# A change to a kernel

A Trainium2 kernel in raw Bass. Each change is traced through the code before it is run; then its result is given, and at the end why.

## The inputs

From the reference program:

~~~python
kernel_name = 'mk_vit_tower_d1_tok_img1024_r4_a5fa00'
~~~

The reference program's inputs, by name, type and shape:

~~~text
x: float32 [32, 3, 96, 96]
L0_tok_W: float32 [256, 768]
L0_tok_b: float32 [256]
L0_tok_pos_embd: float32 [1, 36, 256]
L0_attn_wq: float32 [1024, 256]
L0_attn_wk: float32 [256, 256]
L0_attn_wv: float32 [256, 256]
L0_attn_wo: float32 [256, 1024]
L0_attn_q_norm_w: float32 [64]
L0_attn_k_norm_w: float32 [64]
L0_ffn_w_q: float32 [256, 2048]
L0_ffn_bn_gamma: float32 [2048]
L0_ffn_bn_beta: float32 [2048]
L0_ffn_keys: float32 [8, 64, 2, 128]
L0_ffn_down_embed: float32 [4096, 256]
L0_ffn_up_embed: float32 [4096, 256]
~~~

## The kernel

This version passes the check below. Parts that the changes do not touch are left out, as marked.

~~~python
import concourse.bass as bass
from concourse import mybir
from contextlib import ExitStack
IMAGES = 32
PATCHES = 36
TOK = IMAGES * PATCHES
DIM = 256
FC = DIM // 128
PATCH_DIM = 768
KC = PATCH_DIM // 128
HEADS, KV_HEADS, HD = 16, 4, 64
REP = HEADS // KV_HEADS
QC = HEADS * HD // 128
GIMG = 3
GT = GIMG * PATCHES
NG = -(-IMAGES // GIMG)
PAD_TOK = NG * GT
FH, KD, KEYS, TOPK = 8, 128, 64, 8
NC2 = 2 * FH
EXPERTS = KEYS * KEYS
EC = EXPERTS // 128
NT = TOK // 128
# ... lines 23 to 26 left out
HG = 4
NHG = EC // HG
# ... lines 29 to 31 left out
def vit_block(nc, x_t, tok_w, tok_b, pos, ident_in, bias_in, wq_in, wkv_in, wo_in, qw_in, kw_in,
# ... lines 33 to 39 left out
    AX = mybir.AxisListType
    ds = bass.ds
    ctx = ExitStack()
    with ctx:
        def sb(name, shape, dt, scope=ctx):
            return scope.enter_context(nc.sbuf_tensor(name, shape, dt))
        def sem(name):
            return ctx.enter_context(nc.semaphore(name))
# ... lines 48 to 52 left out
        hT = sb("hT", [128, FC, PAD_TOK], fp32)
        xnT = sb("xnT", [128, FC, TOK], fp32)
        downT = sb("downT", [128, FC, EXPERTS], fp32)
        up = sb("up", [128, EC, DIM], fp32)
        ident = sb("ident", [128, 128], fp32)
# ... lines 58 to 64 left out
        tokw = sb("tokw", [128, KC, DIM], fp32, p1)
        posb = sb("posb", [128, FC, PATCHES], fp32, p1)
        tokb = sb("tokb", [128, FC], fp32, p1)
        wq = sb("wq", [128, FC, HEADS * HD], fp32, p1)
        wkv = sb("wkv", [128, FC, 2 * KV_HEADS * HD], fp32, p1)
# ... lines 70 to 73 left out
        bias = sb("bias", [GT, KV_HEADS, REP, GT], fp32, p1)
        d1 = sb("d1", [128, FC, GT], fp32, p1)
        sq1 = sb("sq1", [128, FC, GT], fp32, p1)
        sqq = sb("sqq", [GT, HEADS + KV_HEADS, HD], fp32, p1)
        msum = sb("msum", [GT, HEADS + KV_HEADS], fp32, p1)
# ... lines 79 to 82 left out
        qT = sb("qT", [128, QC, GT], fp32, p1)
        kT = sb("kT", [128, KV_HEADS // 2, GT], fp32, p1)
        vall = sb("vall", [GT, NG, KV_HEADS * HD], fp32, p1)
        vcur = sb("vcur", [GT, KV_HEADS * HD], fp32, p1)
        sm = sb("sm", [GT, KV_HEADS, REP, GT], fp32, p1)
        nmax = sb("nmax", [GT, KV_HEADS, REP], fp32, p1)
        psums = sb("psums", [GT, HEADS], fp32, p1)
# ... lines 90 to 94 left out
        p2 = ctx
# ... lines 96 to 103 left out
        top_i = sb("top_i", [128, NT, NC2, TOPK], fp32, p2)
# ... lines 105 to 127 left out
        picksT = sb("picksT", [128, 3, 128], fp16, p2)
# ... lines 129 to 136 left out
        sims = sb("sims", [128, 2, NT, KEYS], fp32, p3)
        p3.close()
        onehot_lo = sb("onehot_lo", [128, 128, 128], fp16, p2)
# ... lines 140 to 149 stand in the diff
        const_ready, iota_ready = sem("const_ready"), sem("iota_ready")
        embedded, posb_ready, h_ready = sem("embedded"), sem("posb_ready"), sem("h_ready")
# ... lines 152 to 158 stand in the diff
        biased = [sem(f"biased{g}") for g in range(KV_HEADS)]
        max_ready = [sem(f"max_ready{g}") for g in range(KV_HEADS)]
        exp_ready, pinv_ready, pn_ready, vcur_ready = sem("exp_ready"), sem("pinv_ready"), sem("pn_ready"), sem("vcur_ready")
        pt_ready, pt_copied_act, pt_copied_dve = sem("pt_ready"), sem("pt_copied_act"), sem("pt_copied_dve")
        o_ready, o_copied_act, o_copied_dve = sem("o_ready"), sem("o_copied_act"), sem("o_copied_dve")
        wo_ready, h2_ready = sem("wo_ready"), sem("h2_ready")
# ... lines 165 to 171 left out
        zs_ready, zi_ready, gate_ready, gate16_ready, gate2_ready = (sem(n) for n in ("zs_ready", "zi_ready", "gate_ready", "gate16_ready", "gate2_ready"))
        pickab_ready, mask_ready, masked_ready, key_ready = (sem(n) for n in ("pickab_ready", "mask_ready", "masked_ready", "key_ready"))
        expert_ready, elohi_ready, lohi2_ready = (sem(n) for n in ("expert_ready", "elohi_ready", "lohi2_ready"))
# ... lines 175 to 187 stand in the diff
            sp.dma_start(downT[:], down_in).then_inc(ld_down, 16)
            sp.dma_start(up[:], up_in).then_inc(ld_up, 16)
            sp.dma_start(gamma[:], gamma_in).then_inc(ld_gamma, 16)
# ... lines 191 to 193 left out
            sp.dma_start(wqc[:, 1], ffn_wq[1]).then_inc(ld_wqc[1], 16)
            sp.dma_start(keysT[:], keys_in).then_inc(ld_keys, 16)
            with sp.Fori(1, NC2 // 2) as j:
# ... lines 197 to 207 stand in the diff
            def mean_of_group(g, first=False):
                if not first:
                    pe.wait_ge(d_ready, g)
                    pe.wait_ge(vare_ready, g)
# ... lines 212 to 275 stand in the diff
                        last = mm(ps[:, 2 * b + f, 0:n], tokw[:, k, f * 128:(f + 1) * 128], xT[:, k, t0:t0 + n],
                                  start=k == 0, stop=k == KC - 1)
                        if k == KC - 1:
# ... lines 279 to 281 left out
            pe.wait_ge(ld_ident, 16)
# ... lines 283 to 310 stand in the diff
                    last = mm(ps[:, b, 0:BLK], mean_w[:], hT[:, f, b * BLK:(b + 1) * BLK], start=f == 0, stop=f == FC - 1)
# ... lines 312 to 345 left out
                router_sim(2 * j + 1, 1)
# ... lines 347 to 366 stand in the diff
                pe.wait_ge(gated, t + 1)
                for k in range(NTG):
                    if not (first and k < 4):
                        pe.wait_ge(acts_ready, t * NTG + k - 3)
                    for n in range(TG):
                        tok = k * TG + n
                        last = mm(ps[:, 2 + k % 4, n * EC:(n + 1) * EC], onehot_lo[:, :, tok], gated_hi[:, :, tok],
                                  start=True, stop=True)
                    last.then_inc(gate_mm, 1)
            def up_product(t, first=False):
                pe.wait_ge(acts_ready, (t + 1) * NTG)
                if not first:
                    pe.wait_ge(up_copied, t)
                for c in range(EC):
                    for f in range(FC):
                        last = mm(ps[:, 6 + f, 0:128], up[:, c, f * 128:(f + 1) * 128],
                                  act_h[:, ds(t % 2, 1), c, :].rearrange("p o t -> p (o t)"), start=c == 0, stop=c == EC - 1)
                last.then_inc(up_ready, 1)
# ... lines 385 to 409 stand in the diff
            act.dma_start(posb[:], pos).then_inc(ld_pos, 16)
            act.dma_start(tokb[:], tok_b).then_inc(ld_tokb, 16)
            act.dma_start(ident[:], ident_in).then_inc(ld_ident, 16)
# ... lines 413 to 416 left out
            def square_d(g, first=False):
                act.wait_ge(d_ready, g + 1)
# ... lines 419 to 433 stand in the diff
                  scale=rinv[:, HEADS + KV_HEADS:HEADS + KV_HEADS + 1]).then_inc(v_ready, 1)
# ... lines 435 to 488 stand in the diff
                act.wait_ge(d2_ready, b + 1)
# ... lines 490 to 496 left out
            def affine(c, s, first=False):
                act.wait_ge(bnb_ready, c + 1)
                if not first:
                    act.wait_ge(sim_ready, c - 1)
                for b in range(NB):
                    last = A(qb[:, s, b * BLK:(b + 1) * BLK], ps[:, 3 * s + b, 0:BLK], ACT.Identity,
                             bias=bnb[:, s:s + 1], scale=bna[:, s:s + 1])
                last.then_inc(qb_ready, 1)
            def copy_sim(c, s, first=False):
                act.wait_ge(sim_ready, c + 1)
                if not first:
                    act.wait_ge(topi_ready, c - 1)
                A(sims[:, s, 0:8, :].rearrange("p t k -> p (t k)"), ps[:, 6, :], ACT.Copy)
                A(sims[:, s, 8, :], ps[:, 7, 0:KEYS], ACT.Copy).then_inc(sim_copied, 1)
            affine(0, 0, first=True)
            affine(1, 1, first=True)
# ... lines 513 to 530 stand in the diff
            def copy_picks(t, first=False):
# ... lines 532 to 538 stand in the diff
                    act.wait_ge(sum_ready, t)
# ... lines 540 to 562 stand in the diff
            V = nc.vector
            def centre(g, first=False):
                dve.wait_ge(mean_ready, g + 1)
                if not first:
# ... lines 567 to 618 stand in the diff
                V.tensor_tensor(hT[:, :, ds(g * GT, GT)], hT[:, :, ds(g * GT, GT)],
                                ps[:, 6, 0:FC * GT].rearrange("p (f t) -> p f t", t=GT), ALU.add).then_inc(h2_ready, 1)
# ... lines 621 to 627 left out
            for b, (t0, n) in enumerate(blocks1):
                for f in range(FC):
                    dve.wait_ge(embedded, 2 * b + f + 1)
                    V.tensor_tensor(hT[:, f, t0:t0 + n].rearrange("p (b t) -> p b t", t=PATCHES),
                                    ps[:, 2 * b + f, 0:n].rearrange("p (b t) -> p b t", t=PATCHES),
                                    spread(posb[:, f, :], 1, n // PATCHES), ALU.add).then_inc(h_ready, 1)
            dve.wait_ge(h_ready, FC * len(blocks1))
# ... lines 635 to 669 stand in the diff
            dve.wait_ge(h2_ready, NG)
# ... lines 671 to 674 left out
            for b in range(NB):
                dve.wait_ge(root_ready, b + 1)
                V.reciprocal(root[:, b % 2], root[:, b % 2]).then_inc(rroot_ready, 1)
# ... lines 678 to 684 stand in the diff
                last.then_inc(stats_ready, 1)
                dve.wait_ge(stats_ready, c + 1)
                dve.nop(nofuse=True)
# ... lines 688 to 693 stand in the diff
                V.tensor_scalar(bna[:, s:s + 1], gamma[:, ds(c, 1)], rstd[:, 0:1], None, ALU.mult).then_inc(bna_ready, 1)
                dve.wait_ge(bna_ready, c + 1)
# ... lines 696 to 702 stand in the diff
                dve.nop(nofuse=True)
# ... lines 704 to 709 stand in the diff
                    last = V.max_index(best_i[:, s, t, :], best_s[:, s, t, :], sims[:, s, t, :])
# ... lines 711 to 734 stand in the diff
                for h in range(FH):
                    last = V.max(best[:, h, :], comb[:, h].rearrange("p a b -> p (a b)"))
                last.then_inc(best_ready, 1)
                dve.wait_ge(best_ready, t + 1)
# ... lines 739 to 744 stand in the diff
                dve.wait_ge(pick_ready, t + 1)
# ... lines 746 to 779 left out
            def one_hots(t, first=False):
# ... lines 781 to 794 left out
            def gate_hidden(t):
                dve.wait_ge(gelu_ready, (t + 1) * NHG)
                for k in range(NTG):
                    dve.wait_ge(gate_mm, t * NTG + k + 1)
                    h = act_h[:, ds(t % 2, 1), :, k * TG:(k + 1) * TG].rearrange("p o c t -> p (o c) t")
                    V.scalar_tensor_tensor(h, ps[:, 2 + k % 4, :].rearrange("p (t c) -> p c t", c=EC), 1.0 / GATE_SCALE, h,
# ... lines 801 to 815 stand in the diff
            P = nc.gpsimd
            NQK = HEADS + KV_HEADS + 1
# ... lines 818 to 823 left out
            def normalise_p(g, first=False):
                pool.wait_ge(pinv_ready, g + 1)
                if not first:
                    pool.wait_ge(pt_ready, g)
                P.tensor_tensor(pn[:], sm[:].rearrange("p a b k -> p (a b) k"), spread(pinv[:], 2, GT), ALU.mult).then_inc(pn_ready, 1)
            def current_v(g, first=False):
                pool.wait_ge(v_ready, g + 1)
                if not first:
                    pool.wait_ge(o_ready, g)
                P.tensor_copy(vcur[:], vall[:, ds(g, 1), :].rearrange("p o n -> p (o n)")).then_inc(vcur_ready, 1)
            P.memset(mean_w[:], 1.0 / DIM)
            P.memset(half_neg[:], -0.5)
            P.memset(eps_ln[:], LN_EPS)
            P.memset(hT[:, :, TOK:PAD_TOK], 0.0).then_inc(const_ready, 1)
# ... lines 838 to 851 left out
            def batch_root(c):
                pool.wait_ge(bnv_ready, c + 1)
                P.tensor_tensor(rstd[:], bnv[:], half_neg[:, 0:1], ALU.pow).then_inc(rstd_ready, 1)
            def keep_top(c, s):
                pool.wait_ge(topi_ready, c + 1)
                P.tensor_copy(top_s[:, :, ds(c, 1), :].rearrange("p t o k -> p t (o k)"), best_s[:, s])
# ... lines 858 to 881 stand in the diff
    from concourse import mybir
# ... lines 883 to 891 left out
    hidden = (k > q) | (k < q - 16) | (k // PATCHES != q // PATCHES)
# ... lines 893 to 921 left out
~~~

## The check

Each version is built for the chip and then run in the instruction-level simulator with its race detector on. The run must end, and the outputs must be finite and agree with the reference within bounds. A version can fail by a data race, a semaphore race, a deadlock, NaN or inf, wrong values, a read of memory that it has not written, or a refusal by the build. The simulator fills memory that was never written with NaN and refuses most reads of bytes that still belong to an earlier tile. The race detector takes semaphore waits and drains, with what follows from them, as order. Queue order serves between TensorE's matmuls and transposes, except in the row-tile case below; on another engine it does not order a compute instruction's write after an earlier compute instruction's read, whatever the distance. It also counts as data races, when nothing orders them, two engines on one PSUM bank and 32-partition quadrant, reads included; two matmuls from different row tiles of one tiling mode into one bank and quadrant; and two Pool instructions in which different Q7 cores both read or both write the same 16 partitions, the cores being counted from each operand's start partition. A wait on an engine's compute instruction covers its earlier compute instructions. Most reads of SBUF or PSUM bytes last written under another tensor's name are refused, padding included.

## Change 1, to the kernel above

~~~diff
--- before.py
+++ after.py
@@ -140,10 +140,12 @@
         gated_hi = sb("gated_hi", [128, EC, 128], fp16, p2)
         act_h = sb("act_h", [128, 2, EC, 128], fp32, p2)
         upout = sb("upout", [128, FC, 128], fp32, p2)
-        outs = sb("outs", [128, 2, FC, 128], fp32, p2)
+        outs = sb("outs", [128, FC, 128], fp32, p2)
         ps = ctx.enter_context(nc.psum_tensor("ps", [128, 8, 512], fp32))
+        QK_PARTS = ((1, 0, 8), (2, 8, 8), (3, 16, 4))
         ld_x = [sem(f"ld_x{k}") for k in range(KC)]
-        ld_tokw, ld_pos, ld_tokb, ld_ident, ld_bias = (sem(n) for n in ("ld_tokw", "ld_pos", "ld_tokb", "ld_ident", "ld_bias"))
+        ld_tokw = [sem(f"ld_tokw{k}") for k in range(KC)]
+        ld_pos, ld_tokb, ld_ident, ld_bias = (sem(n) for n in ("ld_pos", "ld_tokb", "ld_ident", "ld_bias"))
         ld_wq, ld_wkv, ld_wo, ld_qw, ld_kw = (sem(n) for n in ("ld_wq", "ld_wkv", "ld_wo", "ld_qw", "ld_kw"))
         ld_gamma, ld_beta, ld_keys, ld_down, ld_up = (sem(n) for n in ("ld_gamma", "ld_beta", "ld_keys", "ld_down", "ld_up"))
         ld_wqc = [sem(f"ld_wqc{s}") for s in range(2)]
@@ -152,7 +154,8 @@
         kscale_ready = sem("kscale_ready")
         mean_ready, d_ready, sq_ready, var_ready = sem("mean_ready"), sem("d_ready"), sem("sq_ready"), sem("var_ready")
         q0_ready, q1_ready, kv_ready = sem("q0_ready"), sem("q1_ready"), sem("kv_ready")
-        sqq_ready, msum_ready, vare_ready = sem("sqq_ready"), sem("msum_ready"), sem("vare_ready")
+        sqq_ready = [sem(f"sqq_ready{n}") for n in range(3)]
+        msum_ready, vare_ready = sem("msum_ready"), sem("vare_ready")
         rmsv_ready, rinv_ready, v_ready, qkn_ready = sem("rmsv_ready"), sem("rinv_ready"), sem("v_ready"), sem("qkn_ready")
         qkt_ready, qkt_copied = sem("qkt_ready"), sem("qkt_copied")
         score_ready = [sem(f"score_ready{g}") for g in range(KV_HEADS)]
@@ -175,13 +178,13 @@
         picks_tr, picks_copied, lot_ready, lo_hot, hi_hot, gated = (sem(n) for n in ("picks_tr", "picks_copied", "lot_ready", "lo_hot", "hi_hot", "gated"))
         down_ready, gelu_ready, gate_mm, acts_ready = (sem(n) for n in ("down_ready", "gelu_ready", "gate_mm", "acts_ready"))
         up_ready, up_copied, sum_ready = sem("up_ready"), sem("up_copied"), sem("sum_ready")
-        stored = [sem(f"stored{s}") for s in range(2)]
+        stored = sem("stored")
         block = ctx.enter_context(nc.Block())
         blocks1 = [(0, 432), (432, 432), (864, 288)]
         @block.sync
         def _(sp):
-            sp.dma_start(tokw[:], tok_w).then_inc(ld_tokw, 16)
             for k in range(KC):
+                sp.dma_start(tokw[:, k, :], tok_w[:, k, :]).then_inc(ld_tokw[k], 16)
                 sp.dma_start(xT[:, k, :], x_t[k]).then_inc(ld_x[k], 16)
             sp.dma_start(bias[:], bias_in).then_inc(ld_bias, 16)
             sp.dma_start(wo[:], wo_in).then_inc(ld_wo, 16)
@@ -197,11 +200,10 @@
                 for s in range(2):
                     sp.wait_ge(fq_ready, 2 * j + s - 1)
                     sp.dma_start(wqc[:, s], ffn_wq[ds(2 * j + s, 1)].rearrange("o p f n -> p (o f) n")).then_inc(ld_wqc[s], 16)
-            for t in range(NT):
+            with sp.Fori(0, NT) as t:
                 sp.wait_ge(sum_ready, t + 1)
-                sp.dma_start(out[:, :, t * 128:(t + 1) * 128], outs[:, t % 2]).then_inc(stored[t % 2], 16)
-            sp.wait_ge(stored[0], 16 * ((NT + 1) // 2))
-            sp.wait_ge(stored[1], 16 * (NT // 2))
+                sp.dma_start(out[:, :, ds(t * 128, 128)], outs[:]).then_inc(stored, 16)
+            sp.wait_ge(stored, 16 * NT)
         @block.tensor
         def _(pe):
             mm = nc.tensor.matmul
@@ -212,64 +214,70 @@
                 for f in range(FC):
                     last = mm(ps[:, 0, 0:GT], mean_w[:], hT[:, f, ds(g * GT, GT)], start=f == 0, stop=f == FC - 1)
                 last.then_inc(mean_ready, 1)
-            def project_group(g, first=False):
+            def variance_of_group(g):
                 pe.wait_ge(sq_ready, g + 1)
                 for f in range(FC):
                     last = mm(ps[0:GT, 0, 256:257], sq1[:, f, :], mean_w[:, 0:1], start=f == 0, stop=f == FC - 1)
                 last.then_inc(var_ready, 1)
-                if not first:
-                    pe.wait_ge(qkt_copied, g)
-                for bank, w, c0, done in ((1, wq, 0, q0_ready), (2, wq, 512, q1_ready), (3, wkv, 0, kv_ready)):
-                    for f in range(FC):
-                        last = mm(ps[0:GT, bank, :], d1[:, f, :], w[:, f, c0:c0 + 512], start=f == 0, stop=f == FC - 1)
-                    last.then_inc(done, 1)
-            def transpose_qk(g):
+            def project(bank, w, c0, done):
+                for f in range(FC):
+                    last = mm(ps[0:GT, bank, :], d1[:, f, :], w[:, f, c0:c0 + 512], start=f == 0, stop=f == FC - 1)
+                last.then_inc(done, 1)
+            def transpose_qk(g, free=None):
                 pe.wait_ge(qkn_ready, g + 1)
-                pe.wait_ge(v_ready, g + 1)
+                if free is not None:
+                    pe.wait_ge(o_copied_act, free)
+                    pe.wait_ge(o_copied_dve, free)
                 flat = qkn[:].rearrange("p h d -> p (h d)")
                 for c in range(QC + KV_HEADS // 2):
-                    last = nc.tensor.transpose(ps[:, 1 + c // 4, (c % 4) * GT:(c % 4 + 1) * GT],
+                    last = nc.tensor.transpose(ps[:, (4, 5, 7)[c // 4], (c % 4) * GT:(c % 4 + 1) * GT],
                                                flat[:, c * 128:(c + 1) * 128], ident[0:GT, 0:GT])
                 last.then_inc(qkt_ready, 1)
-            def score_group(g, free):
+            def score_group(g, free=None):
                 pe.wait_ge(qkt_copied, g + 1)
-                if free is not None:
-                    pe.wait_ge(h2_ready, free)
-                for kv in range(KV_HEADS):
+                for kv in (0, 1, 3, 2):
+                    if kv == 2 and free is not None:
+                        pe.wait_ge(h2_ready, free)
                     r0 = 64 * (kv % 2)
                     for i in range(REP):
                         h = kv + KV_HEADS * i
                         last = mm(ps[0:GT, 4 + kv, i * GT:(i + 1) * GT], qT[r0:r0 + 64, h // 2, :],
                                   kT[r0:r0 + 64, kv // 2, :], start=True, stop=True)
                     last.then_inc(score_ready[kv], 1)
-            def attend_group(g, next_scores=True):
+            def transpose_p(g, next_scores=True):
                 pe.wait_ge(pn_ready, g + 1)
-                if next_scores:
-                    pe.wait_ge(biased[KV_HEADS - 1], g + 2)
-                else:
+                if not next_scores:
+                    pe.wait_ge(o_copied_act, g)
+                    pe.wait_ge(o_copied_dve, g)
                     pe.wait_ge(h2_ready, g)
-                for kv in range(KV_HEADS):
+                for kv in (0, 1, 3, 2):
+                    if next_scores:
+                        pe.wait_ge(biased[kv], g + 2)
                     for i in range(REP):
                         last = nc.tensor.transpose(ps[0:GT, 4 + kv, i * GT:(i + 1) * GT], pn[:, REP * kv + i, :],
                                                    ident[0:GT, 0:GT])
-                last.then_inc(pt_ready, 1)
+                    last.then_inc(pt_ready, 1)
+            def attend_group(g):
                 pe.wait_ge(vcur_ready, g + 1)
                 pe.wait_ge(pt_copied_act, g + 1)
-                pe.wait_ge(pt_copied_dve, g + 1)
                 for kv in range(KV_HEADS):
+                    if kv == 2:
+                        pe.wait_ge(pt_copied_dve, g + 1)
                     r0 = 64 * (kv % 2)
                     last = mm(ps[r0:r0 + 64, 4 + kv // 2, 0:REP * GT], vcur[:, kv * HD:(kv + 1) * HD],
                               pT[:, kv].rearrange("p i q -> p (i q)"), start=True, stop=True)
-                last.then_inc(o_ready, 1)
+                    if kv % 2:
+                        last.then_inc(o_ready, 1)
                 pe.wait_ge(o_copied_act, g + 1)
-                pe.wait_ge(o_copied_dve, g + 1)
                 for f in range(FC):
-                    for c in range(QC):
+                    for n, c in enumerate((0, 2, 4, 6, 1, 3, 5, 7)):
+                        if f == 0 and n == 4:
+                            pe.wait_ge(o_copied_dve, g + 1)
                         last = mm(ps[:, 6, f * GT:(f + 1) * GT], wo[:, c, f * 128:(f + 1) * 128], oT[:, c, :],
-                                  start=c == 0, stop=c == QC - 1)
+                                  start=n == 0, stop=n == QC - 1)
                 last.then_inc(wo_ready, 1)
-            pe.wait_ge(ld_tokw, 16)
             for k in range(KC):
+                pe.wait_ge(ld_tokw[k], 16)
                 pe.wait_ge(ld_x[k], 16)
                 for b, (t0, n) in enumerate(blocks1):
                     for f in range(FC):
@@ -283,28 +291,42 @@
             pe.wait_ge(ld_wq, 16)
             pe.wait_ge(ld_wkv, 16)
             mean_of_group(0, first=True)
-            project_group(0, first=True)
+            variance_of_group(0)
+            project(1, wq, 0, q0_ready)
+            project(2, wq, 512, q1_ready)
+            project(3, wkv, 0, kv_ready)
             mean_of_group(1)
             transpose_qk(0)
-            score_group(0, None)
-            project_group(1)
+            variance_of_group(1)
+            project(1, wq, 0, q0_ready)
+            score_group(0)
+            project(2, wq, 512, q1_ready)
+            project(3, wkv, 0, kv_ready)
             mean_of_group(2)
-            transpose_qk(1)
-            pe.wait_ge(biased[KV_HEADS - 1], 1)
-            score_group(1, None)
             pe.wait_ge(ld_wo, 16)
-            with pe.Fori(1, NG - 2) as i:
-                project_group(i + 1)
-                attend_group(i - 1)
-                mean_of_group(i + 2)
-                transpose_qk(i + 1)
-                score_group(i + 1, i)
-            project_group(NG - 1)
-            attend_group(NG - 3)
-            transpose_qk(NG - 1)
-            score_group(NG - 1, NG - 2)
-            attend_group(NG - 2)
-            attend_group(NG - 1, next_scores=False)
+            def attention_step(i, first=False, projections=True, means=True):
+                if first:
+                    for kv in range(KV_HEADS):
+                        pe.wait_ge(biased[kv], 1)
+                transpose_qk(i + 1, None if first else i)
+                if projections:
+                    variance_of_group(i + 2)
+                    project(1, wq, 0, q0_ready)
+                score_group(i + 1, None if first else i)
+                if projections:
+                    project(2, wq, 512, q1_ready)
+                    project(3, wkv, 0, kv_ready)
+                transpose_p(i)
+                if means:
+                    mean_of_group(i + 3)
+                attend_group(i)
+            attention_step(0, first=True)
+            with pe.Fori(1, NG - 3) as i:
+                attention_step(i)
+            attention_step(NG - 3, means=False)
+            attention_step(NG - 2, projections=False, means=False)
+            transpose_p(NG - 1, next_scores=False)
+            attend_group(NG - 1)
             for b in range(NB):
                 pe.wait_ge(h2_ready, NG)
                 for f in range(FC):
@@ -347,20 +369,24 @@
             router_q(NC2 - 1, 1, 16 * (NC2 // 2))
             router_sim(NC2 - 2, 0)
             router_sim(NC2 - 1, 1)
-            def down_product(t, k, first=False):
-                if not first:
-                    pe.wait_ge(gelu_ready, t * NHG + k - 1)
-                for i in range(HG):
-                    c = HG * k + i
-                    for f in range(FC):
-                        last = mm(ps[:, k % 2, i * 128:(i + 1) * 128], downT[:, f, c * 128:(c + 1) * 128],
-                                  xnT[:, f, ds(t * 128, 128)], start=f == 0, stop=f == FC - 1)
-                last.then_inc(down_ready, 1)
-            def transpose_picks(t):
+            def down_products(t, picks=None):
+                for k in range(NHG):
+                    if k == 0 and picks is not None:
+                        pe.wait_ge(picks_copied, picks)
+                    if picks is not None or k > 1:
+                        pe.wait_ge(gelu_ready, t * NHG + k - 1)
+                    for i in range(HG):
+                        c = HG * k + i
+                        for f in range(FC):
+                            last = mm(ps[:, k % 2, i * 128:(i + 1) * 128], downT[:, f, c * 128:(c + 1) * 128],
+                                      xnT[:, f, ds(t * 128, 128)], start=f == 0, stop=f == FC - 1)
+                    last.then_inc(down_ready, 1)
+            def transpose_picks(t, hidden):
+                pe.wait_ge(gelu_ready, hidden * NHG)
                 pe.wait_ge(lohi2_ready, t + 1)
                 pe.wait_ge(gate2_ready, t + 1)
                 for n, a in enumerate((lo2, hi2, gate2)):
-                    last = nc.tensor.transpose(ps[:, 6, n * 128:(n + 1) * 128], a[:].rearrange("p a b -> p (a b)"), ident[:])
+                    last = nc.tensor.transpose(ps[:, 0, n * 128:(n + 1) * 128], a[:].rearrange("p a b -> p (a b)"), ident[:])
                 last.then_inc(picks_tr, 1)
             def gate_matrices(t, first=False):
                 pe.wait_ge(lo_hot, t + 1)
@@ -385,25 +411,23 @@
             pe.wait_ge(ld_down, 16)
             pe.wait_ge(ld_up, 16)
             pe.wait_ge(sim_copied, NC2)
-            for k in range(NHG):
-                down_product(0, k, first=k < 2)
-            transpose_picks(0)
-            def expert_tile(t, first=False, last=False):
-                gate_matrices(t, first)
-                if not last:
-                    for k in range(NHG - 2):
-                        down_product(t + 1, k)
-                    if not first:
-                        pe.wait_ge(up_copied, t)
-                    transpose_picks(t + 1)
-                    for k in range(NHG - 2, NHG):
-                        down_product(t + 1, k)
-                    pe.wait_ge(picks_copied, t + 2)
-                up_product(t, first)
-            expert_tile(0, first=True)
-            with pe.Fori(1, NT - 1) as t:
-                expert_tile(t)
-            expert_tile(NT - 1, last=True)
+            down_products(0)
+            transpose_picks(0, 1)
+            down_products(1, picks=1)
+            gate_matrices(0, first=True)
+            transpose_picks(1, 2)
+            up_product(0, first=True)
+            gate_matrices(1)
+            transpose_picks(2, 2)
+            down_products(2, picks=3)
+            with pe.Fori(2, NT - 1) as t:
+                gate_matrices(t)
+                transpose_picks(t + 1, t + 1)
+                up_product(t - 1)
+                down_products(t + 1, picks=t + 2)
+            gate_matrices(NT - 1)
+            up_product(NT - 2)
+            up_product(NT - 1)
         @block.scalar
         def _(act):
             A = nc.scalar.activation
@@ -419,15 +443,13 @@
                 if not first:
                     act.wait_ge(var_ready, g)
                 A(sq1[:], d1[:], ACT.Square).then_inc(sq_ready, 1)
-            def square_qk(g, first=False):
-                if not first:
-                    act.wait_ge(msum_ready, g)
-                act.wait_ge(q0_ready, g + 1)
-                A(sqq[:, 0:8, :].rearrange("p h d -> p (h d)"), ps[0:GT, 1, :], ACT.Square)
-                act.wait_ge(q1_ready, g + 1)
-                A(sqq[:, 8:16, :].rearrange("p h d -> p (h d)"), ps[0:GT, 2, :], ACT.Square)
-                act.wait_ge(kv_ready, g + 1)
-                A(sqq[:, 16:20, :].rearrange("p h d -> p (h d)"), ps[0:GT, 3, 0:256], ACT.Square).then_inc(sqq_ready, 1)
+            def square_qk(g, part, first=False):
+                bank, h0, n = QK_PARTS[part]
+                if not first:
+                    act.wait_ge(msum_ready, g * 3)
+                act.wait_ge((q0_ready, q1_ready, kv_ready)[part], g + 1)
+                A(sqq[:, h0:h0 + n, :].rearrange("p h d -> p (h d)"), ps[0:GT, bank, 0:n * HD],
+                  ACT.Square).then_inc(sqq_ready[part], 1)
             def copy_v(g):
                 act.wait_ge(rinv_ready, g + 1)
                 A(vall[:, ds(g, 1), :].rearrange("p o n -> p (o n)"), ps[0:GT, 3, 256:512], ACT.Copy,
@@ -435,54 +457,63 @@
             def copy_qk(g, first=False):
                 act.wait_ge(qkt_ready, g + 1)
                 if not first:
-                    act.wait_ge(score_ready[KV_HEADS - 1], g)
+                    act.wait_ge(score_ready[2], g)
                 for n in range(2):
-                    A(qT[:, 4 * n:4 * n + 4, :], ps[:, 1 + n, 0:4 * GT].rearrange("p (c t) -> p c t", t=GT), ACT.Copy)
-                A(kT[:], ps[:, 3, 0:2 * GT].rearrange("p (c t) -> p c t", t=GT), ACT.Copy,
+                    A(qT[:, 4 * n:4 * n + 4, :], ps[:, 4 + n, 0:4 * GT].rearrange("p (c t) -> p c t", t=GT), ACT.Copy)
+                A(kT[:], ps[:, 7, 0:2 * GT].rearrange("p (c t) -> p c t", t=GT), ACT.Copy,
                   scale=kscale[:, 0:1]).then_inc(qkt_copied, 1)
-            def exps(g):
-                for kv in range(KV_HEADS):
-                    act.wait_ge(max_ready[kv], g + 1)
-                    for i in range(REP):
-                        last = A(sm[:, kv, i, :], sm[:, kv, i, :], ACT.Exp, bias=nmax[:, kv, i:i + 1],
-                                 accum_out=psums[:, REP * kv + i:REP * kv + i + 1])
+            def exps(g, kv):
+                act.wait_ge(max_ready[kv], g + 1)
+                for i in range(REP):
+                    last = A(sm[:, kv, i, :], sm[:, kv, i, :], ACT.Exp, bias=nmax[:, kv, i:i + 1],
+                             accum_out=psums[:, REP * kv + i:REP * kv + i + 1])
                 last.then_inc(exp_ready, 1)
             def copy_pt(g):
-                act.wait_ge(pt_ready, g + 1)
+                act.wait_ge(pt_ready, g * KV_HEADS + 2)
                 for kv in range(2):
                     last = A(pT[:, kv].rearrange("p i q -> p (i q)"), ps[0:GT, 4 + kv, 0:REP * GT], ACT.Copy)
                 last.then_inc(pt_copied_act, 1)
             def copy_o(g):
-                act.wait_ge(o_ready, g + 1)
+                act.wait_ge(o_ready, g * 2 + 1)
                 A(oT[:, 0:QC:2, :], ps[:, 4, 0:REP * GT].rearrange("p (c t) -> p c t", t=GT), ACT.Copy).then_inc(o_copied_act, 1)
             act.wait_ge(kscale_ready, 1)
             square_d(0, first=True)
-            square_qk(0, first=True)
+            for part in range(3):
+                square_qk(0, part, first=True)
+            square_d(1)
             copy_v(0)
-            square_d(1)
             copy_qk(0, first=True)
-            exps(0)
-            square_qk(1)
+            square_qk(1, 0)
+            exps(0, 0)
+            exps(0, 1)
+            square_qk(1, 1)
+            exps(0, 3)
+            square_qk(1, 2)
+            exps(0, 2)
+            square_d(2)
             copy_v(1)
-            square_d(2)
-            copy_qk(1)
-            with act.Fori(1, NG - 2) as i:
-                exps(i)
-                square_qk(i + 1)
-                copy_pt(i - 1)
-                copy_v(i + 1)
-                copy_o(i - 1)
-                square_d(i + 2)
+            def attention_step(i, projections=True, means=True):
                 copy_qk(i + 1)
-            exps(NG - 2)
-            square_qk(NG - 1)
-            copy_pt(NG - 3)
-            copy_v(NG - 1)
-            copy_o(NG - 3)
-            copy_qk(NG - 1)
-            exps(NG - 1)
-            copy_pt(NG - 2)
-            copy_o(NG - 2)
+                if projections:
+                    square_qk(i + 2, 0)
+                exps(i + 1, 0)
+                exps(i + 1, 1)
+                if projections:
+                    square_qk(i + 2, 1)
+                exps(i + 1, 3)
+                if projections:
+                    square_qk(i + 2, 2)
+                copy_pt(i)
+                exps(i + 1, 2)
+                if means:
+                    square_d(i + 3)
+                copy_o(i)
+                if projections:
+                    copy_v(i + 2)
+            with act.Fori(0, NG - 3) as i:
+                attention_step(i)
+            attention_step(NG - 3, means=False)
+            attention_step(NG - 2, projections=False, means=False)
             copy_pt(NG - 1)
             copy_o(NG - 1)
             for b in range(NB):
@@ -513,18 +544,19 @@
             copy_sim(0, 0, first=True)
             affine(2, 0)
             copy_sim(1, 1, first=True)
-            with act.Fori(1, NC2 // 2 - 1) as j:
+            affine(3, 1)
+            with act.Fori(2, NC2 // 2) as j:
+                copy_sim(2 * j - 2, 0)
+                affine(2 * j, 0)
+                copy_sim(2 * j - 1, 1)
                 affine(2 * j + 1, 1)
-                copy_sim(2 * j, 0)
-                affine(2 * j + 2, 0)
-                copy_sim(2 * j + 1, 1)
-            affine(NC2 - 1, 1)
             copy_sim(NC2 - 2, 0)
             copy_sim(NC2 - 1, 1)
-            def gelu(t, k):
-                act.wait_ge(down_ready, t * NHG + k + 1)
-                A(act_h[:, ds(t % 2, 1), HG * k:HG * (k + 1), :].rearrange("p o c t -> p (o c t)"), ps[:, k % 2, :],
-                  ACT.Gelu_apprx_tanh).then_inc(gelu_ready, 1)
+            def gelus(t):
+                for k in range(NHG):
+                    act.wait_ge(down_ready, t * NHG + k + 1)
+                    A(act_h[:, ds(t % 2, 1), HG * k:HG * (k + 1), :].rearrange("p o c t -> p (o c t)"), ps[:, k % 2, :],
+                      ACT.Gelu_apprx_tanh).then_inc(gelu_ready, 1)
             def exp_gates(t):
                 act.wait_ge(dif_ready, t + 1)
                 A(ex[:], dif[:], ACT.Exp).then_inc(ex_ready, 1)
@@ -532,7 +564,7 @@
                 act.wait_ge(picks_tr, t + 1)
                 if not first:
                     act.wait_ge(gated, t)
-                A(picksT[:].rearrange("p n t -> p (n t)"), ps[:, 6, 0:384], ACT.Copy).then_inc(picks_copied, 1)
+                A(picksT[:].rearrange("p n t -> p (n t)"), ps[:, 0, 0:384], ACT.Copy).then_inc(picks_copied, 1)
             def copy_up(t, first=False):
                 act.wait_ge(up_ready, t + 1)
                 if not first:
@@ -540,23 +572,26 @@
                 for f in range(FC):
                     last = A(upout[:, f, :], ps[:, 6 + f, 0:128], ACT.Copy)
                 last.then_inc(up_copied, 1)
-            def expert_tile(t, first=False):
-                for k in range(3):
-                    gelu(t + 1, k)
-                exp_gates(t + 1)
-                for k in range(3, NHG - 2):
-                    gelu(t + 1, k)
+            exp_gates(0)
+            gelus(0)
+            exp_gates(1)
+            copy_picks(0, first=True)
+            gelus(1)
+            copy_picks(1)
+            copy_up(0, first=True)
+            exp_gates(2)
+            copy_picks(2)
+            exp_gates(3)
+            gelus(2)
+            with act.Fori(2, NT - 2) as t:
                 copy_picks(t + 1)
-                for k in range(NHG - 2, NHG):
-                    gelu(t + 1, k)
-                copy_up(t, first)
-            exp_gates(0)
-            for k in range(NHG):
-                gelu(0, k)
-            copy_picks(0, first=True)
-            expert_tile(0, first=True)
-            with act.Fori(1, NT - 1) as t:
-                expert_tile(t)
+                exp_gates(t + 2)
+                copy_up(t - 1)
+                gelus(t + 1)
+            copy_picks(NT - 1)
+            copy_up(NT - 3)
+            gelus(NT - 1)
+            copy_up(NT - 2)
             copy_up(NT - 1)
         @block.vector
         def _(dve):
@@ -567,52 +602,49 @@
                     dve.wait_ge(kv_ready, g)
                     dve.wait_ge(sq_ready, g)
                 V.tensor_tensor(d1[:], hT[:, :, ds(g * GT, GT)], spread(ps[:, 0, 0:GT], 1, FC), ALU.subtract).then_inc(d_ready, 1)
-            def rms_sums(g, first=False):
+            def layer_norm_variance(g, first=False):
                 dve.wait_ge(var_ready, g + 1)
                 if not first:
                     dve.wait_ge(rinv_ready, g)
                 V.tensor_scalar(rmsv[:, HEADS + KV_HEADS:], ps[0:GT, 0, 256:257], LN_EPS, None, ALU.add)
                 V.tensor_scalar(vare[:], ps[0:GT, 0, 256:257], LN_EPS, RMS_EPS, ALU.add, ALU.mult).then_inc(vare_ready, 1)
-                dve.wait_ge(sqq_ready, g + 1)
-                V.reduce_sum(msum[:], sqq[:], AX.X).then_inc(msum_ready, 1)
-                dve.wait_ge(msum_ready, g + 1)
+            def rms_sums(g, part):
+                _, h0, n = QK_PARTS[part]
+                dve.wait_ge(sqq_ready[part], g + 1)
+                V.reduce_sum(msum[:, h0:h0 + n], sqq[:, h0:h0 + n, :], AX.X).then_inc(msum_ready, 1)
+            def rms_values(g):
+                dve.wait_ge(msum_ready, g * 3 + 3)
                 dve.wait_ge(vare_ready, g + 1)
                 V.tensor_scalar(rmsv[:, 0:HEADS + KV_HEADS], msum[:], 1.0 / HD, vare[:, 0:1], ALU.mult, ALU.add).then_inc(rmsv_ready, 1)
             def normalise_qk(g, first=False):
                 dve.wait_ge(rinv_ready, g + 1)
                 if not first:
                     dve.wait_ge(qkt_ready, g)
-                for bank, h0, n in ((1, 0, 8), (2, 8, 8), (3, 16, 4)):
+                for bank, h0, n in QK_PARTS:
                     if bank == 3:
                         dve.wait_ge(v_ready, g + 1)
                     last = V.tensor_tensor(qkn[:, h0:h0 + n, :], ps[0:GT, bank, 0:n * HD].rearrange("p (h d) -> p h d", d=HD),
                                            spread(rinv[:, h0:h0 + n], 2, HD), ALU.mult)
                 last.then_inc(qkn_ready, 1)
-            def bias_scores(g, first=False):
-                if not first:
+            def add_bias(g, kv, first=False):
+                if kv == 0 and not first:
                     dve.wait_ge(pn_ready, g)
-                def add_bias(kv):
-                    dve.wait_ge(score_ready[kv], g + 1)
-                    V.tensor_tensor(sm[:, kv].rearrange("p i k -> p (i k)"), ps[0:GT, 4 + kv, 0:REP * GT],
-                                    bias[:, kv].rearrange("p i k -> p (i k)"), ALU.add).then_inc(biased[kv], 1)
-                def neg_max(kv):
-                    dve.wait_ge(biased[kv], g + 1)
-                    V.reduce_max(nmax[:, kv, :], sm[:, kv], AX.X, negate=True).then_inc(max_ready[kv], 1)
-                add_bias(0)
-                for kv in range(1, KV_HEADS):
-                    add_bias(kv)
-                    neg_max(kv - 1)
-                neg_max(KV_HEADS - 1)
+                dve.wait_ge(score_ready[kv], g + 1)
+                V.tensor_tensor(sm[:, kv].rearrange("p i k -> p (i k)"), ps[0:GT, 4 + kv, 0:REP * GT],
+                                bias[:, kv].rearrange("p i k -> p (i k)"), ALU.add).then_inc(biased[kv], 1)
+            def neg_max(g, kv):
+                dve.wait_ge(biased[kv], g + 1)
+                V.reduce_max(nmax[:, kv, :], sm[:, kv], AX.X, negate=True).then_inc(max_ready[kv], 1)
             def invert_sums(g):
-                dve.wait_ge(exp_ready, g + 1)
+                dve.wait_ge(exp_ready, (g + 1) * KV_HEADS)
                 V.reciprocal(pinv[:], psums[:]).then_inc(pinv_ready, 1)
             def copy_pt(g):
-                dve.wait_ge(pt_ready, g + 1)
+                dve.wait_ge(pt_ready, (g + 1) * KV_HEADS)
                 for kv in range(2, KV_HEADS):
                     last = V.tensor_copy(pT[:, kv].rearrange("p i q -> p (i q)"), ps[0:GT, 4 + kv, 0:REP * GT])
                 last.then_inc(pt_copied_dve, 1)
             def copy_o(g):
-                dve.wait_ge(o_ready, g + 1)
+                dve.wait_ge(o_ready, (g + 1) * 2)
                 V.tensor_copy(oT[:, 1:QC:2, :], ps[:, 5, 0:REP * GT].rearrange("p (c t) -> p c t", t=GT)).then_inc(o_copied_dve, 1)
             def residual(g):
                 dve.wait_ge(wo_ready, g + 1)
@@ -635,35 +667,47 @@
             dve.wait_ge(const_ready, 1)
             dve.wait_ge(ld_bias, 16)
             centre(0, first=True)
-            rms_sums(0, first=True)
+            layer_norm_variance(0, first=True)
+            for part in range(3):
+                rms_sums(0, part)
+            rms_values(0)
+            centre(1)
             normalise_qk(0, first=True)
-            centre(1)
-            bias_scores(0, first=True)
-            rms_sums(1)
+            def softmax_step(g, first=False, projections=True):
+                if projections:
+                    layer_norm_variance(g + 1)
+                add_bias(g, 0, first)
+                if projections:
+                    rms_sums(g + 1, 0)
+                add_bias(g, 1, first)
+                neg_max(g, 0)
+                add_bias(g, 3, first)
+                neg_max(g, 1)
+                add_bias(g, 2, first)
+                neg_max(g, 3)
+                neg_max(g, 2)
+                if projections:
+                    rms_sums(g + 1, 1)
+                    rms_sums(g + 1, 2)
+                    rms_values(g + 1)
+            softmax_step(0, first=True)
+            centre(2)
             invert_sums(0)
             normalise_qk(1)
-            centre(2)
-            bias_scores(1)
-            with dve.Fori(1, NG - 2) as i:
-                rms_sums(i + 1)
-                invert_sums(i)
-                copy_pt(i - 1)
-                normalise_qk(i + 1)
-                copy_o(i - 1)
-                residual(i - 1)
-                centre(i + 2)
-                bias_scores(i + 1)
-            rms_sums(NG - 1)
-            invert_sums(NG - 2)
-            copy_pt(NG - 3)
-            normalise_qk(NG - 1)
-            copy_o(NG - 3)
-            residual(NG - 3)
-            bias_scores(NG - 1)
-            copy_pt(NG - 2)
-            invert_sums(NG - 1)
-            copy_o(NG - 2)
-            residual(NG - 2)
+            def attention_step(i, projections=True, means=True):
+                softmax_step(i + 1, projections=projections)
+                copy_pt(i)
+                if means:
+                    centre(i + 3)
+                invert_sums(i + 1)
+                copy_o(i)
+                if projections:
+                    normalise_qk(i + 2)
+                residual(i)
+            with dve.Fori(0, NG - 3) as i:
+                attention_step(i)
+            attention_step(NG - 3, means=False)
+            attention_step(NG - 2, projections=False, means=False)
             copy_pt(NG - 1)
             copy_o(NG - 1)
             residual(NG - 1)
@@ -678,7 +722,7 @@
                 dve.wait_ge(rroot_ready, b + 1)
                 V.tensor_tensor(xnT[:, :, b * BLK:(b + 1) * BLK], xnT[:, :, b * BLK:(b + 1) * BLK],
                                 spread(root[:, b % 2], 1, FC), ALU.mult).then_inc(xn_ready, 1)
-            def batch_norm(c, s, first=False):
+            def batch_variance(c, s):
                 dve.wait_ge(fq_ready, c + 1)
                 for b in range(NB):
                     last = V.bn_stats(stats[:, b, :], ps[:, 3 * s + b, 0:BLK])
@@ -688,6 +732,7 @@
                 V.bn_aggr(mv[:], stats[:].rearrange("p b n -> p (b n)")).then_inc(mv_ready, 1)
                 dve.wait_ge(mv_ready, c + 1)
                 V.tensor_scalar(bnv[:], mv[:, 1:2], LN_EPS, None, ALU.add).then_inc(bnv_ready, 1)
+            def batch_scale(c, s, first=False):
                 dve.wait_ge(rstd_ready, c + 1)
                 if not first:
                     dve.wait_ge(qb_ready, c - 1)
@@ -696,7 +741,7 @@
                 V.tensor_scalar(bnm[:], mv[:, 0:1], bna[:, s:s + 1], None, ALU.mult).then_inc(bnm_ready, 1)
                 dve.wait_ge(bnm_ready, c + 1)
                 V.tensor_scalar(bnb[:, s:s + 1], beta[:, ds(c, 1)], bnm[:, 0:1], None, ALU.subtract).then_inc(bnb_ready, 1)
-            def top_keys(c, s, first=False):
+            def top_values(c, s, first=False):
                 dve.wait_ge(sim_copied, c + 1)
                 if not first:
                     dve.wait_ge(top_kept, c - 1)
@@ -704,6 +749,7 @@
                 for t in range(NT):
                     last = V.max(best_s[:, s, t, :], sims[:, s, t, :])
                 last.then_inc(tops_ready, 1)
+            def top_places(c, s):
                 dve.wait_ge(tops_ready, c + 1)
                 dve.nop(nofuse=True)
                 for t in range(NT):
@@ -711,24 +757,25 @@
                 last.then_inc(topi_ready, 1)
             dve.wait_ge(ld_gamma, 16)
             dve.wait_ge(ld_beta, 16)
-            batch_norm(0, 0, first=True)
-            batch_norm(1, 1, first=True)
-            top_keys(0, 0, first=True)
-            batch_norm(2, 0)
-            top_keys(1, 1, first=True)
-            with dve.Fori(1, NC2 // 2 - 1) as j:
-                batch_norm(2 * j + 1, 1)
-                top_keys(2 * j, 0)
-                batch_norm(2 * j + 2, 0)
-                top_keys(2 * j + 1, 1)
-            batch_norm(NC2 - 1, 1)
-            top_keys(NC2 - 2, 0)
-            top_keys(NC2 - 1, 1)
-            def choose(t, first=False):
+            for c in range(2):
+                batch_variance(c, c)
+                batch_scale(c, c, first=True)
+            def router_step(c, s, first=False):
+                batch_variance(c, s)
+                top_values(c - 2, s, first)
+                batch_scale(c, s)
+                top_places(c - 2, s)
+            router_step(2, 0, first=True)
+            router_step(3, 1, first=True)
+            with dve.Fori(2, NC2 // 2) as j:
+                router_step(2 * j, 0)
+                router_step(2 * j + 1, 1)
+            for s in range(2):
+                top_values(NC2 - 2 + s, s)
+                top_places(NC2 - 2 + s, s)
+            def best_scores(t, first=False):
                 sx = top_s[:, ds(t, 1), 0:FH, :].rearrange("p o h k -> p (o h) k")
                 sy = top_s[:, ds(t, 1), FH:NC2, :].rearrange("p o h k -> p (o h) k")
-                ix = top_i[:, ds(t, 1), 0:FH, :].rearrange("p o h k -> p (o h) k")
-                iy = top_i[:, ds(t, 1), FH:NC2, :].rearrange("p o h k -> p (o h) k")
                 V.tensor_tensor(comb[:], spread(sx, 3, TOPK), spread(sy, 2, TOPK), ALU.add).then_inc(comb_ready, 1)
                 dve.wait_ge(comb_ready, t + 1)
                 dve.nop(nofuse=True)
@@ -739,6 +786,9 @@
                 if not first:
                     dve.wait_ge(ex_ready, t)
                 V.tensor_tensor(dif[:], best[:], best[:, :, 0:1].broadcast_to([128, FH, TOPK]), ALU.subtract).then_inc(dif_ready, 1)
+            def choose(t, first=False):
+                ix = top_i[:, ds(t, 1), 0:FH, :].rearrange("p o h k -> p (o h) k")
+                iy = top_i[:, ds(t, 1), FH:NC2, :].rearrange("p o h k -> p (o h) k")
                 for h in range(FH):
                     last = V.max_index(pick[:, h, :], best[:, h, :], comb[:, h].rearrange("p a b -> p (a b)"))
                 last.then_inc(pick_ready, 1)
@@ -801,15 +851,20 @@
                                            ALU.mult, ALU.mult).then_inc(acts_ready, 1)
             dve.wait_ge(top_kept, NC2)
             dve.wait_ge(iota_ready, 1)
+            best_scores(0, first=True)
             choose(0, first=True)
+            best_scores(1)
             one_hots(0, first=True)
-            gate_hidden(0)
             choose(1)
-            one_hots(1)
-            with dve.Fori(1, NT - 1) as t:
+            def expert_step(t):
                 gate_hidden(t)
-                choose(t + 1)
+                best_scores(t + 2)
                 one_hots(t + 1)
+                choose(t + 2)
+            with dve.Fori(0, NT - 2) as t:
+                expert_step(t)
+            gate_hidden(NT - 2)
+            one_hots(NT - 1)
             gate_hidden(NT - 1)
         @block.gpsimd
         def _(pool):
@@ -858,24 +913,21 @@
                 P.tensor_copy(top_i[:, :, ds(c, 1), :].rearrange("p t o k -> p t (o k)"), best_i[:, s]).then_inc(top_kept, 1)
             batch_root(0)
             batch_root(1)
-            keep_top(0, 0)
-            batch_root(2)
-            keep_top(1, 1)
-            with pool.Fori(1, NC2 // 2 - 1) as j:
+            with pool.Fori(1, NC2 // 2) as j:
+                batch_root(2 * j)
+                keep_top(2 * j - 2, 0)
                 batch_root(2 * j + 1)
-                keep_top(2 * j, 0)
-                batch_root(2 * j + 2)
-                keep_top(2 * j + 1, 1)
-            batch_root(NC2 - 1)
+                keep_top(2 * j - 1, 1)
             keep_top(NC2 - 2, 0)
             keep_top(NC2 - 1, 1)
-            def final_sum(t, s, wait_store):
+            def final_sum(t, first=False):
                 pool.wait_ge(up_copied, t + 1)
-                if wait_store is not None:
-                    pool.wait_ge(stored[s], wait_store)
-                P.tensor_tensor(outs[:, s], upout[:], hT[:, :, ds(t * 128, 128)], ALU.add).then_inc(sum_ready, 1)
-            for t in range(NT):
-                final_sum(t, t % 2, 16 * (t // 2) if t >= 2 else None)
+                if not first:
+                    pool.wait_ge(stored, t * 16)
+                P.tensor_tensor(outs[:], upout[:], hT[:, :, ds(t * 128, 128)], ALU.add).then_inc(sum_ready, 1)
+            final_sum(0, first=True)
+            with pool.Fori(1, NT) as t:
+                final_sum(t)
 def kernel(**inputs):
     import numpy as np
     import concourse.bacc as bacc
~~~

### Trace

1. The diff in order, with NG=11, GT=108, NT=9, NHG=8, KV_HEADS=4, NC2=16.
   - `outs` goes from two slots to one, `stored` from two semaphores to one, `ld_tokw` and `sqq_ready` become lists, and `QK_PARTS` is new.
   - SP: `tokw` loads per k; the output store becomes a `Fori`.
   - PE attention: projections are split, q/k transposes move to banks 4, 5, 7, scores go in order 0,1,3,2, `pt_ready` is raised per kv, and `o_ready` after kv 1 and kv 3.
   - PE experts: picks transpose into bank 0; products are reordered.
   - ACT: squares, exps, copies and gelus are reordered; the router loop is regrouped with its order unchanged.
   - DVE: rms sums in three parts, `softmax_step`, a split router step, and `best_scores` split from `choose`.
   - Pool: only router order and `final_sum` change. `normalise_p` and `current_v` have no hunk.

2. Loads. `tokw[:, k, :]` arrives under `ld_tokw[k]`, and PE waits for 16 on it before using that k. Each semaphore has one DMA, so the full 16 means landed. Closed.

3. Output slot. `final_sum(1)` waits `stored` 16, `final_sum(8)` waits 128, and SP issues store t only after `sum_ready` t+1. Could two stores share the count in flight? Store t+1 needs `sum_ready` t+2, which needs `stored` at (t+1)*16. Only one store is ever in flight, so the count is clean.

4. Banks 1 to 3. `project(1, ...)` for group 1 comes after `transpose_qk(0)`, which waits `qkn_ready` 1. `normalise_qk(0)` has by then read banks 1, 2 and 3, and before bank 3 it waited `v_ready`, so `copy_v(0)` is also covered. In step i, `qkn_ready` i+2 does the same for group i+2. `d1` is overwritten by `centre(i+3)` only after `kv_ready` i+3 and `sq_ready` i+3. Closed.

5. Banks 4, 5, 7, 6. In step 0 `biased[kv]` 1 frees them. In step 1 `transpose_qk(2, 1)` waits for both `o_copied` semaphores at 1, and the DVE one also follows the read of bank 7 in `copy_pt(0)`. Scores into 4, 5, 7 follow `qkt_copied`, and kv 2 into bank 6 waits `h2_ready` i. Transposed probabilities follow `biased[kv]` i+2. The output product into bank 6 follows `pt_copied_dve`. ACT reads 4 and 5 while PE writes 7 and 6, which are different banks. Closed.

6. Bank 0. `mean_of_group(3)` in step 0 waits `d_ready` 3 and `vare_ready` 3. `variance_of_group(3)` waits `sq_ready` 4, which follows `d_ready` 4. Closed.

7. DVE rewrites. `rms_sums(2,0)` writes `msum` after `normalise_qk(1)` waited `rinv_ready` 2, which follows the `msum` read. `sm`, `nmax` and `psums` are protected by `pn_ready` g before `add_bias(g,0)`. Closed.

8. `pt_ready` counts. After the change it reaches 4 per group. Which consumers moved? ACT waits g*4+2 and DVE (g+1)*4. Pool keeps:
   `pool.wait_ge(pt_ready, g)`
   For g=1 this is met after one kv of group 0, while PE still reads `pn` for kv 1, 3, 2. Does anything else order the write? `normalise_p(1)` also waits `pinv_ready` 2. DVE issues `invert_sums(1)` after `copy_pt(0)`, which waited `pt_ready` 4. For any g, `pinv_ready` g+1 implies `pt_ready` 4g. The stale threshold does no harm here.

9. `o_ready` counts. It now rises twice per group, after kv 1 and after kv 3. ACT waits g*2+1 and DVE (g+1)*2. Pool keeps:
   `pool.wait_ge(v_ready, g + 1)`
   `pool.wait_ge(o_ready, g)`
   before `P.tensor_copy(vcur[:], ...)`.
   For g=1 the value 1 is reached when kv 1 of group 0 completes. PE then still issues kv 2 and kv 3, with `vcur[:, kv * HD:(kv + 1) * HD]` as the stationary operand. kv 2 may even be held at `pt_copied_dve` 1.

10. Is that gap closed elsewhere, as in step 8? `v_ready` 2 comes from `copy_v(1)` in the ACT prologue, before any `copy_o`. `pinv_ready` 2 follows `copy_pt(0)` and `centre(3)`; the latter needs `mean_ready` 4, which PE raises before `attend_group(0)`. DVE's `copy_o(0)`, the wait for `o_ready` 2, comes after `invert_sums(1)`. `rmsv_ready` for group 2 is also raised in `softmax_step(1)`, before `copy_o(0)`. None of these covers kv 2 and 3.

11. A later trip, g=5. Pool waits `o_ready` 5, reached inside group 2, whereas freeing `vcur` from group 4 needs 10. `v_ready` 6 comes from `copy_v(5)` in ACT step 3, after `copy_o(3)` saw `o_ready` 7. `pinv_ready` 6 follows `copy_pt(4)`, which needs only the transposes of group 4. Group 5's values can be written while, or before, `attend_group(4)` reads group 4's. `attend_group` waits only for `vcur_ready` g+1 as a minimum, so it does not hold Pool back. The last group, g=10, has the same gap.

12. Pool's call order in this phase is left out. A call placed ahead of `current_v(g)` that waits for a DVE event after `copy_o(g-1)`, such as the root of group g+2, could order it. The wait that guards `vcur` in the printed helper does not.

13. Could the attention part hang? DVE step i needs `var_ready` i+3, whose PE matmul needs `qkn_ready` i+2 and `sq_ready` i+3, both from step i-1 or the prologue. PE's kv 2 scores need `h2_ready` i, from DVE step i-1. No cycle appears in the printed calls.

14. Expert part. Bank 0 for picks waits `gelu_ready`, and the next product waits `picks_copied`. `transpose_picks(2, 2)` follows `gate_matrices(1)`, whose `gated` 2 needs the copied picks of tile 1. `gelus(t+1)` reuses the `act_h` slot of t-1 after `copy_up(t-1)`. `up_product(8)` waits `up_copied` 8. These close.

15. Router. `batch_root(c)` rewrites `rstd` after `bnv_ready` c+1, which DVE raises after its `bna_ready` c wait. `mv` is rewritten after `bnm_ready`. No printed line makes a fault here.

16. Weighing. The doubled `o_ready` against Pool's unchanged threshold leaves the write of `vcur` unordered with PE's reads from the second group on. The `pt_ready` mismatch is masked by `pinv_ready`. The single store slot and bank moves hold. All `o_ready` increments are PE's and in order, so the fault is one of memory rather than of the semaphore. Wrong values could follow, but the detector should report the unordered accesses first. The forecast is a data race on `vcur`, with the left-out Pool order as the only reservation.

Verdict before the run: it fails with a data race (chance of passing: 10 in 100).

### Result

The version failed with a data race.

~~~text
RaceCondition: Single-core race (core 0)
WRITE(vcur) without proper synchronization with prior op READ(vcur) which is PE instruction #139, but this WRITE is only synchronized with PE instructions through #138.
Prior Instruction I-298 :  PE Matmult wait:S[pt_copied_dve]>=1 out=[dt.float32@ps_set+2560:[[4096, 64], [1, 432]]] in=[dt.float32@pT_set+864:[[1728, 108], [1, 432]], dt.float32@vcur_set+128:[[256, 108], [1, 64]]] start_tensor_calc=True stop_tensor_calc=True tile_size=(128, 64) tile_position=(0, 0) 
Current Instruction I-3599 :  PL TensorCopy out=[dt.float32@vcur_set:[[256, 108], [1, 256]]] in=[dt.float32@vall_set:R[Pool_tmp_3604][[2816, 108], [1, 256]]]  update:S[vcur_ready]++1
~~~

## Trying a fix

Step 9 found this. READ #139 takes `vcur_set+128`, kv 2 of group 0, waiting `pt_copied_dve` 1; the Pool `TensorCopy` WRITE is covered only through #138, kv 1, the first `o_ready` raise. Step 8's stale `pt_ready` threshold is the same slip, mended too.

~~~diff
--- before.py
+++ after.py
@@ -880,10 +880,10 @@
                 pool.wait_ge(pinv_ready, g + 1)
                 if not first:
-                    pool.wait_ge(pt_ready, g)
+                    pool.wait_ge(pt_ready, g * KV_HEADS)
                 P.tensor_tensor(pn[:], sm[:].rearrange("p a b k -> p (a b) k"), spread(pinv[:], 2, GT), ALU.mult).then_inc(pn_ready, 1)
             def current_v(g, first=False):
                 pool.wait_ge(v_ready, g + 1)
                 if not first:
-                    pool.wait_ge(o_ready, g)
+                    pool.wait_ge(o_ready, g * 2)
                 P.tensor_copy(vcur[:], vall[:, ds(g, 1), :].rearrange("p o n -> p (o n)")).then_inc(vcur_ready, 1)
             P.memset(mean_w[:], 1.0 / DIM)
~~~

`o_ready` 2g follows kv 3 of group g-1, hence all four reads of `vcur`; `pt_ready` 4g follows all transposes of `pn`. The next increments need `vcur_ready` or `pn_ready` g+1, so counts stay clean. For g=1 the higher value needs `copy_pt(0)`, which needs `pn_ready` 1; the left-out Pool order likely supplies that first. A deadlock there, or a second race hidden by the first, is the remaining risk. Chance of passing: 86 in 100.

The patched version passed the check.

The run ended and passed, so no race on `vcur` remains in the simulator and the deadlock over left-out Pool order, at which the forecast guessed, did not occur; the patched version was not run on a chip. The `o_ready` hunk cures the fault, giving up only the unsafe early write of `vcur`. The `pt_ready` hunk, not tested alone, restates order that step 8 found.

## Why change 1 failed

Before the change the single `o_ready` increment came after kv 3, so `g` meant that `g` whole groups had been read. The deciding rule, from the check's text, is that a wait covers PE only up to the instruction whose increment meets it.

A chip could give wrong values too. The Trainium skill's overview calls unsynced concurrent access to the same memory a real hazard, and group 0 could multiply by group 1's values. Not run.

The trace in hindsight. The forecast was right. Steps 9 to 11 decided it and hold: two `o_ready` increments per group against an unchanged `g`, with no cover from `v_ready` or `pinv_ready`. Step 12 rested on left-out Pool calls; the message settles that no order there covers kv 2. Step 8's cover by `pinv_ready` g+1 follows from the printed lines.

To carry over. When a change makes a semaphore rise more often per loop trip, recompute the threshold of every waiter, including those on engines whose helpers the diff does not touch. For each threshold left as it was, find which instruction now meets it and which later reads or writes neither it nor another wait covers.
